# A change to a kernel

A Trainium2 kernel in raw Bass. Each change is traced through the code before it is run; then its result is given, and at the end why.

## The inputs

The reference program's inputs, by name, type and shape:

~~~text
L0_attn_x: float32 [2, 1024, 512]
L0_attn_ln_gamma: float32 [512]
L0_attn_ln_beta: float32 [512]
L0_attn_W_in: float32 [512, 8]
L0_attn_b_in: float32 [8]
L0_attn_decay_logit: float32 [8]
L0_attn_W_out: float32 [8, 512]
L0_attn_b_out: float32 [512]
L0_attn_D_skip: float32 [512]
L0_attn_W_down: float32 [512, 8]
L0_attn_b_down: float32 [8]
L0_attn_W_up: float32 [8, 512]
L0_attn_b_up: float32 [512]
L0_ffn_W1: float32 [2048, 512]
L0_ffn_W2: float32 [512, 2048]
L0_ffn_W3: float32 [2048, 512]
L1_attn_W_qkv: float32 [1536, 512]
L1_attn_b_qkv: float32 [1536]
L1_attn_W_out: float32 [512, 512]
L1_attn_b_out: float32 [512]
L1_ffn_w_gate: float32 [512, 2048]
L1_ffn_w_up: float32 [512, 2048]
L1_ffn_w_down: float32 [2048, 512]
~~~

## The kernel

This version passes the check below. Parts that the changes do not touch are left out, as marked.

~~~python
from contextlib import ExitStack
from dataclasses import dataclass
import concourse.bass as bass
from concourse import mybir
F32 = mybir.dt.float32
F32R = mybir.dt.float32r
BF16 = mybir.dt.bfloat16
ALU = mybir.AluOpType
ACT = mybir.ActivationFunctionType
AX_X = mybir.AxisListType.X
P = 128
B, S, D = 2, 1024, 512
T = B * S
NT = T // P
KD = D // P
# ... lines 16 to 18 left out
W = 512
TT = T // W
HEADS, E = 16, 32
VC = 2 * E + 1
EPS = 1e-5
def alloc(nc, ctx):
    sems = []
    def sb(name, shape, dt=F32):
        return ctx.enter_context(nc.sbuf_tensor(name, shape, dt))
    def ps(name, shape, dt=F32):
        return ctx.enter_context(nc.psum_tensor(name, shape, dt))
    def sem(name):
        sems.append(nc.alloc_semaphore(name))
        return sems[-1]
    ctx.callback(lambda: sems and nc.clear_and_free_semaphores(sems))
    return sb, ps, sem
def phase(nc, program, *args):
    program(nc, *args)
    nc.all_engine_barrier()
class Tally:
    def __init__(self, sem):
        self.sem, self.n = sem, 0
# ... lines 41 to 56 left out
def layer_zero(nc, t, ident, x_hi, x_lo, spare, half_turned, parked, raw_at, ahead):
# ... lines 58 to 64 left out
    Q = NT // QUARTERS
# ... lines 66 to 69 left out
    with ExitStack() as ctx:
        sb, ps, named = alloc(nc, ctx)
        def sem(name):
            return named("z_" + name)
# ... lines 74 to 80 left out
        at = nc.sbuf_base
# ... lines 82 to 98 left out
        stack = nc.alloc_sbuf_tensor_at("state_stack", [P, W], F32R, offset=late + 16 * D)
# ... lines 100 to 118 left out
        both = sb("both", [P, 2 * R])
# ... lines 120 to 124 left out
        rest = sb("rest", [P, NT, R])
# ... lines 126 to 140 left out
        turned, x_round, x_split = sem("turned"), sem("x_round"), sem("x_split")
# ... lines 142 to 159 left out
        block = ctx.enter_context(nc.Block())
# ... lines 161 to 341 left out
        def _(pe):
            def turn(q, k, bank):
                if k == 0:
                    pe.wait_ge(n1_done, Q * q + Q)
                for j in range(J):
                    mm = pe.transpose(bank[:, j * P:(j + 1) * P], n1[q][:, j, k * P:(k + 1) * P], ident[:, :])
                mm.then_inc(turned, 1)
# ... lines 349 to 402 left out
            def turn_wide():
                pe.wait_ge(low_kept, QUARTERS)
                for k in range(KD):
                    mm = pe.transpose(p_side[0:R + 1, 1, k * P:(k + 1) * P], wide_t[:, k, 0:R + 1], ident[:, :])
                mm.then_inc(setup_done, 1)
            def hidden(u, c, j):
# ... lines 409 to 417 left out
                for k in range(KD):
                    pe.matmul(acc[:, c % 2], gu_hi[:, c, j, k], x_hi[:, t, k], start=(k == 0), stop=False)
                    pe.matmul(acc[:, c % 2], gu_hi[:, c, j, k], x_lo[:, t, k], start=False, stop=False)
                    mm = pe.matmul(acc[:, c % 2], gu_lo[:, c, j, k], x_hi[:, t, k], start=False, stop=(k == KD - 1))
                mm.then_inc(done, 1)
            def output(u, j):
# ... lines 424 to 429 left out
                for c in range(NC):
                    pe.matmul(p_out[:, j % 2], h_hi[:, u % 2, c, rows], d_hi[:, c], start=(c == 0), stop=False)
                    pe.matmul(p_out[:, j % 2], h_hi[:, u % 2, c, rows], d_lo[:, c], start=False, stop=False)
                    mm = pe.matmul(p_out[:, j % 2], h_lo[:, u % 2, c, rows], d_hi[:, c], start=False, stop=(c == NC - 1))
                mm.then_inc(out_done, 1)
            def turn_u(q):
# ... lines 436 to 441 left out
                for j in range(J):
                    mm = pe.transpose(p_side[0:R + 1, 0, j * P:(j + 1) * P], u_tok[:, Q * q + j], ident[:, :])
                mm.then_inc(u_turned, 1)
            def widen(q, j):
                if j == 0:
                    pe.wait_ge(s_split, q + 1)
                    for i in range(J):
                        mm = pe.matmul(p_side[:, 0, R * i:R * i + R], stack[0:64 + R + 1, i * P:(i + 1) * P],
# ... lines 450 to 461 left out
            def turn_hf(q):
                pe.wait_ge(hf_done, q + 1)
                pe.wait_ge(x2_done, Q * q + 3)
                for j in range(J):
                    mm = pe.transpose(p_side[0:R + 1, 1, j * P:(j + 1) * P], hf[:, j], ident[:, :])
# ... lines 467 to 535 left out
            def turn_last(q, k, bank):
# ... lines 537 to 546 left out
                for j in range(J):
                    mm = pe.transpose(bank[:, j * P:(j + 1) * P], res[:, Q * q + j, k * P:(k + 1) * P], ident[:, :])
                mm.then_inc(turned, 1)
            def project(m):
# ... lines 551 to 555 left out
                for k in range(KD):
                    pe.matmul(ahead.bank[:, m], ahead.hi[:, i, k], x_hi[:, q, k], start=(k == 0), stop=False)
                    pe.matmul(ahead.bank[:, m], ahead.hi[:, i, k], x_lo[:, q, k], start=False, stop=False)
                    mm = pe.matmul(ahead.bank[:, m], ahead.lo[:, i, k], x_hi[:, q, k], start=False, stop=(k == KD - 1))
# ... lines 560 to 590 left out
        def _(act):
# ... lines 592 to 755 left out
        def _(dve):
# ... lines 757 to 817 left out
            def row(o, n):
# ... lines 819 to 882 left out
            def stack_hf_rest(q):
                dve.wait_ge(hf_round, 2 * q + 2)
                dve.tensor_tensor(stack[64:64 + R + 1], p_side[0:R + 1, 1], stack[0:R + 1].bitcast(F32),
                                  ALU.subtract).then_inc(hf_split, 1)
            def add_up(i):
# ... lines 888 to 890 left out
                dve.tensor_tensor(res[:, i], res[:, i], p_side[:, i % 2], ALU.add).then_inc(up_added, 1)
            def product(u, c):
# ... lines 893 to 895 left out
                dve.tensor_tensor(h, h, p_up[:, c % 2], ALU.mult).then_inc(hid_done, 1)
            def lo(u, c):
                dve.wait_ge(hi_done, NC * u + c + 1)
                dve.tensor_tensor(h_lo[:, u % 2, c], hid[:, u % 2, c], h_hi[:, u % 2, c].bitcast(F32),
                                  ALU.subtract).then_inc(lo_done, 1)
            def add(u, j):
# ... lines 902 to 909 left out
                dve.tensor_tensor(r, r, p_out[:, j % 2], ALU.add).then_inc(added, 1)
# ... lines 911 to 922 left out
            for u in range(UNITS):
# ... lines 924 to 980 left out
                for j in range(J):
                    if u >= 1:
                        add(u - 1, j)
# ... lines 984 to 993 left out
            last_moments(2)
            rsqrt(11, quarter(2), mean_neg)
            for j in range(J):
                add(UNITS - 1, j)
                dve.wait_ge(added, J * (UNITS - 1) + j + 1)
                dve.bn_stats(stats[:, 3 * Q + j], res[:, 3 * Q + j]).then_inc(step.up(), 1)
            aggregate(3)
            add_eps(quarter(3))
# ... lines 1002 to 1017 stand in the diff
    QUADS = HEADS // 4
    QK = 2 * B * 2
    BANKS = 4
    with ExitStack() as ctx:
        sb, ps, sem = alloc(nc, ctx)
        raw_w, w_hi, w_lo = ahead.raw, ahead.hi, ahead.lo
        raw_v = sb("raw_v", [P, KD, D])
        v_hi = sb("v_hi", [P, KD, D], F32R)
        v_lo = sb("v_lo", [P, KD, D], F32R)
        bias, scale, consts = ahead.bias, ahead.scale, ahead.consts
        pair_bias = sb("pair_bias", [P, 2])
        one = sb("one", [P, 1])
        val = sb("val", [P, 2, W])
        qk = [sb("qk0", [P, 2, S], F32R), qk_parts]
# ... lines 1032 to 1038 stand in the diff
        qk_rounded, qk_split, v_rounded, v_split = sem("qk_rounded"), sem("qk_split"), sem("v_rounded"), sem("v_split")
        mask_f = sb("mask_f", [P, 2, P])
        mask_loaded, first_loaded = sem("mask_loaded"), sem("first_loaded")
        v_stored = [sem(f"v_stored{i}") for i in range(BANKS)]
        wv_loaded, wv_rounded, wv_split, v_done = sem("wv_loaded"), sem("wv_rounded"), sem("wv_split"), sem("v_done")
        block = ctx.enter_context(nc.Block())
        @block.sync
        def _(sp):
            def load_w(quad, i, first=False):
                if not first:
                    sp.wait_ge(w_split[i], quad)
                sp.dma_start(raw_w[:, i], wqk[quad, i]).then_inc(w_loaded[i], 16)
            def body(it, last):
                if not last:
                    for i in range(2):
                        load_w(it + 1, i)
                for n in range(4):
                    sp.wait_ge(qk_split, QK * it + 2 * n + 2)
                    sp.dma_start(qk_dram[4 * it + n].rearrange("h p n -> p h n"), qk[n % 2][:].bitcast(F32))\
                        .then_inc(qk_stored[n % 2], 16)
            for k in range(KD):
                sp.dma_start(raw_v[:, k], wv[:, k]).then_inc(wv_loaded, 16)
            body(0, False)
            for m in range(NT):
                if m == 0:
                    sp.wait_ge(one_set, 2)
                sp.wait_ge(v_split, m + 1)
                b, tb = divmod(m, S // P)
                to = v_dram.rearrange("(q b) p n -> b p q n", b=B)[b, :, :, tb * 4 * VC:(tb + 1) * 4 * VC]
                sp.dma_start(to, v[:, m % BANKS].rearrange("p q h c -> p q (h c)").bitcast(F32))\
                    .then_inc(v_stored[m % BANKS], 16)
# ... lines 1070 to 1076 stand in the diff
            for b in range(B):
                load_values(sp, v_first, v_dram, 0, b, first_loaded)
            with sp.Fori(1, QUADS - 1) as it:
                body(it, False)
            body(QUADS - 1, True)
            sp.wait_ge(qk_stored[0], 16 * 2 * QUADS)
            sp.wait_ge(first_loaded, 2 * STACKS + 16 * B)
        @block.gpsimd
        def _(pool):
            def split_w(quad, i, first=False):
                pool.wait_ge(w_loaded[i], 16 * (quad + 1))
                if not first:
                    pool.wait_ge(job_done, QK * (quad - 1) + 2 * i + 6)
                pool.tensor_tensor(w_hi[:, i].rearrange("p k m -> p (k m)"), raw_w[:, i].rearrange("p k m -> p (k m)"),
                                   one[:, :].to_broadcast([P, D]), ALU.mult).then_inc(w_rounded[i], 1)
                pool.wait_ge(w_rounded[i], quad + 1)
                pool.tensor_tensor(w_lo[:, i], raw_w[:, i], w_hi[:, i].bitcast(F32), ALU.subtract).then_inc(w_split[i], 1)
            pool.memset(one[:], 1.0).then_inc(one_set, 1)
            pool.memset(v[:, :, :, :, 2 * E:].bitcast(F32), 1.0).then_inc(one_set, 1)
            pool.wait_ge(one_set, 2)
            for k in range(KD):
                pool.wait_ge(wv_loaded, 16 * KD)
# ... lines 1099 to 1104 stand in the diff
        @block.tensor
        def _(pe):
            def body(it, first):
                for m in range(BANKS if first else 0, QK):
                    i, t = m // 2 % 2, 2 * (m // 4) + m % 2
                    if m in (0, 2):
                        pe.wait_ge(w_split[i], it + 1)
                    pe.wait_ge(job_used, QK * it + m + 1 - BANKS)
                    for k in range(KD):
                        for y, (w, x) in enumerate(((w_hi, x_hi), (w_hi, x_lo), (w_lo, x_hi))):
                            mm = pe.matmul(p_job[:, m % BANKS], w[:, i, k], x[:, t, k], start=(k + y == 0),
                                           stop=(k == KD - 1 and y == 2))
                    mm.then_inc(job_done, 1)
            body(0, True)
            pe.wait_ge(wv_split, KD)
            for m in range(NT):
                if m >= BANKS:
                    pe.wait_ge(v_split, m + 1 - BANKS)
                for k in range(KD):
                    for y, (w, x) in enumerate(((v_hi, x_hi), (v_hi, x_lo), (v_lo, x_hi))):
                        mm = pe.matmul(p_v[:, m % BANKS], x[:, m // 4, k, m % 4 * P:(m % 4 + 1) * P], w[:, k], start=(k + y == 0),
                                       stop=(k == KD - 1 and y == 2))
                mm.then_inc(v_done, 1)
            with pe.Fori(1, QUADS) as it:
                body(it, False)
        @block.scalar
        def _(act):
            def body(it, first):
                for m in range(QK):
                    i = m // 2 % 2
                    act.wait_ge(job_done, QK * it + m + 1)
                    if m in (0, 2):
                        act.wait_ge(w_biased[i], it + 1)
                    if not (first and m < 2):
                        act.wait_ge(qk_split, QK * it + m - 1)
                    act.activation(val[:, m % 2], p_job[:, m % BANKS], ACT.Identity, bias=pair_bias[:, i:i + 1],
                                   scale=scale[:, 0:1]).then_inc(job_used, 1)
            act.wait_ge(consts, 32)
            body(0, True)
            for m in range(NT):
                act.wait_ge(v_done, m + 1)
                if m >= BANKS:
                    act.wait_ge(v_stored[m % BANKS], 16 * (m // BANKS))
                act.activation(v[:, m % BANKS, :, :, 0:E], p_v[:, m % BANKS].rearrange("p (q h e) -> p q h e", q=QUADS, h=4),
                               ACT.Copy).then_inc(v_rounded, 1)
            with act.Fori(1, QUADS) as it:
                body(it, False)
        @block.vector
        def _(dve):
            def body(it, first):
                for m in range(QK):
                    if m in (0, 2):
                        i = m // 2
                        if not first:
                            dve.wait_ge(job_used, QK * (it - 1) + m + 6)
                        dve.tensor_copy(pair_bias[:, i:i + 1], bias[:, bass.ds(2 * it + i, 1)]).then_inc(w_biased[i], 1)
                    part = m % 2
                    dve.wait_ge(job_used, QK * it + m + 1)
                    if part == 0 and not (first and m < 4):
                        dve.wait_ge(qk_stored[m // 2 % 2], 16 * (2 * it + m // 4))
                    hi, lo = (qk[m // 2 % 2][:, half, part * W:(part + 1) * W] for half in range(2))
                    dve.tensor_copy(hi, val[:, m % 2]).then_inc(qk_rounded, 1)
                    dve.wait_ge(qk_rounded, QK * it + m + 1)
                    dve.tensor_tensor(lo, val[:, m % 2], hi.bitcast(F32), ALU.subtract).then_inc(qk_split, 1)
            dve.wait_ge(consts, 32)
            dve.tensor_scalar(bias[:], bias[:], scale[:, 0:1], None, ALU.mult).then_inc(scale_done, 1)
            dve.wait_ge(scale_done, 1)
            body(0, True)
            for m in range(NT):
                dve.wait_ge(v_rounded, m + 1)
                dve.tensor_tensor(v[:, m % BANKS, :, :, E:2 * E], p_v[:, m % BANKS].rearrange("p (q h e) -> p q h e", q=QUADS, h=4),
                                  v[:, m % BANKS, :, :, 0:E].bitcast(F32), ALU.subtract).then_inc(v_split, 1)
            dve.wait_ge(mask_loaded, 16)
# ... lines 1178 to 1184 stand in the diff
    HB = B * 4
# ... lines 1186 to 1224 stand in the diff
            if count > 0:
# ... lines 1226 to 1353 stand in the diff
def layer_end(nc, t, x_at, x_hi, x_lo, raw, raw_in, o_stored, o_dram, sum_dram, inv_dram, parked, out):
    UNITS = TT * NG
    J = W // P
    QUADS = HEADS // 4
    FLAT = KD * P
    with ExitStack() as ctx:
        sb, ps, named = alloc(nc, ctx)
        def sem(name):
            return named("e_" + name)
# ... lines 1363 to 1367 left out
        at = nc.sbuf_base
        sb("e_hid_slab", [P, 2 * NC * W])
        hid = nc.alloc_sbuf_tensor_at("e_hid", [P, 2, NC, W], F32, offset=at)
        h_lo = nc.alloc_sbuf_tensor_at("e_h_lo", [P, 2, NC, W], F32R, offset=at)
# ... lines 1372 to 1374 left out
        top = sb("top", [P, 2, W])
        less = sb("less", [P, 2, W])
        first = sb("first", [P, 2, W], BF16)
        both = sb("both2", [P, 2, W], BF16)
        vote = sb("vote", [P, 2, W], BF16)
        bias = sb("v_bias_sb", [P, QUADS])
        b_row = sb("bo_row", [P, D])
        inv_t = sb("inv_t", [P, HEADS * T // P])
        size = 4 * KD * W
        place = [(x_at + q * size, x_at + (TT + q) * size) for q in range(TT)]
        wo_hi, wo_lo = (nc.alloc_sbuf_tensor_at(n, [P, QUADS, D], F32R, offset=place[0][i]) for i, n in enumerate(("wo_hi", "wo_lo")))
        place = place[1:] + [(gu_at, gu_at + size)]
        o_sum, o_half = ([nc.alloc_sbuf_tensor_at(f"{n}{q}", [P, QUADS, W], F32, offset=place[q][i]) for q in range(TT)]
# ... lines 1388 to 1397 left out
        stored = [sem(f"stored{q}") for q in range(TT)]
# ... lines 1399 to 1404 left out
        block = ctx.enter_context(nc.Block())
# ... lines 1406 to 1411 left out
        LAST = [("unit", u) for u in range(UNITS - 1)] + [("rows", 0), ("unit", UNITS - 1)] + [("rows", q) for q in range(1, TT)]
# ... lines 1413 to 1420 left out
        def _(sp):
# ... lines 1422 to 1438 left out
            def load_inv(n):
                q, quad = divmod(n, QUADS)
# ... lines 1441 to 1447 left out
            def load_o(q):
                sp.wait_ge(up_done, free_after(q))
                for half, to in enumerate((o_sum[q], o_half[q])):
                    sp.dma_start(to[:], o_dram[:, half, :, q * W:(q + 1) * W].rearrange("q p t -> p q t")).then_inc(o_in[q], 16)
            def store(q):
                for j in range(0, J, 2):
                    a = slice(J * q + j, J * q + j + 2)
                    sp.wait_ge(added, J * turn_of["rows", q] + j + 2)
                    sp.dma_start(rows[:, a], res[:, a]).then_inc(stored[q], 16)
            sp.dma_start(bias[:], t["v_bias"]).then_inc(const_in, 16)
# ... lines 1458 to 1462 left out
            for semaphore in o_stored:
                sp.wait_ge(semaphore, 32 * (2 * HEADS * B // len(o_stored)))
            sp.dma_start(inv_t[:], sum_dram.rearrange(flat, k=2)).then_inc(sums_in, 16)
# ... lines 1466 to 1489 left out
        def _(pool):
            step = Tally(pool_step)
            def split(k, hi, lo):
# ... lines 1493 to 1528 left out
        def _(pe):
            def hidden(u, c):
                n, g, x = NC * u + c, u // TT, u % TT
                for j, (acc, done) in enumerate(((p_gate, gate_done), (p_up, up_done))):
# ... lines 1533 to 1536 left out
                    for k in range(KD):
                        pe.matmul(acc[:, c % 2], gu_hi[:, c, j, k], x_hi[:, x, k], start=(k == 0), stop=False)
                        pe.matmul(acc[:, c % 2], gu_hi[:, c, j, k], x_lo[:, x, k], start=False, stop=False)
                        mm = pe.matmul(acc[:, c % 2], gu_lo[:, c, j, k], x_hi[:, x, k], start=False, stop=(k == KD - 1))
                    mm.then_inc(done, 1)
            def output(n, j):
                what, u = LAST[n]
# ... lines 1544 to 1559 left out
                for c in range(NC):
                    pe.matmul(bank(n, j), hi[:, c, rows], w_hi[:, c], start=(c == 0), stop=False)
                    pe.matmul(bank(n, j), hi[:, c, rows], w_lo[:, c], start=False, stop=False)
                    mm = pe.matmul(bank(n, j), lo[:, c, rows], w_hi[:, c], start=False, stop=(c == NC - 1))
# ... lines 1564 to 1574 left out
        def _(act):
            def silu(u, c):
                n = NC * u + c
                act.wait_ge(gate_done, n + 1)
                if u >= 2:
                    act.wait_ge(out_done, J * (u - 1))
                act.activation(hid[:, u % 2, c], p_gate[:, c % 2], ACT.Silu).then_inc(silu_done, 1)
                act.wait_ge(hid_done, n + 1)
                if n >= 2:
                    act.wait_ge(compared, 3 * (n // 2))
                act.activation(mag[:, c % 2], hid[:, u % 2, c], ACT.Abs).then_inc(mag_done, 1)
            def round_rows(q, quad):
                act.wait_ge(divided, QUADS * q + quad + 1)
                act.activation(o_hi[q][:, quad], o_sum[q][:, quad], ACT.Identity,
                               bias=bias[:, quad:quad + 1]).then_inc(o_round, 1)
            for u in range(UNITS):
                for c in range(1 if u == 1 else 0, NC):
                    silu(u, c)
                    if u == UNITS - 1:
                        if c == 0:
                            act.wait_ge(const_in, 32)
                        round_rows(0, c)
                if u == 0:
                    silu(1, 0)
                for c in range(NC):
                    act.wait_ge(kept, NC * u + c + 1)
                    act.activation(h_hi[:, u % 2, c], hid[:, u % 2, c], ACT.Copy).then_inc(hi_done, 1)
            for q in range(1, TT):
                for quad in range(QUADS):
                    round_rows(q, quad)
        @block.vector
        def _(dve):
# ... lines 1607 to 1613 left out
            def choose(u):
# ... lines 1615 to 1625 left out
                dve.tensor_tensor(first[:, 0], first[:, 0], lead, ALU.subtract).then_inc(step.up(), 1)
                dve.tensor_tensor(first[:, 1], first[:, 1], lead, ALU.add).then_inc(step.up(), 1)
                dve.wait_ge(step.sem, step.n)
                for c, (votes, op, bound) in enumerate(((vote[:, 0], ALU.is_ge, 1.0), (first[:, 0], ALU.is_le, 0.0),
                                                        (vote[:, 1], ALU.is_ge, 1.0), (first[:, 1], ALU.is_le, 0.0))):
                    dve.scalar_tensor_tensor(hid[:, s, c], votes, bound, hid[:, s, c], op, ALU.mult).then_inc(kept, 1)
            def product(u, c):
# ... lines 1633 to 1635 left out
                dve.tensor_tensor(hid[:, s, c], hid[:, s, c], p_up[:, c % 2], ALU.mult).then_inc(hid_done, 1)
            def keep_low(u):
                s = u % 2
                for c in range(NC):
                    dve.wait_ge(hi_done, NC * u + c + 1)
                    dve.tensor_tensor(h_lo[:, s, c], hid[:, s, c], h_hi[:, s, c].bitcast(F32),
                                      ALU.subtract).then_inc(lo_done, 1)
            def add(n):
                what, u = LAST[n]
                for j in range(J):
# ... lines 1646 to 1651 left out
                    dve.tensor_tensor(res[:, i], res[:, i], bank(n, j), ALU.add).then_inc(added, 1)
            def divide(q, quad):
                n = QUADS * q + quad
                dve.wait_ge(inv_in[n % RING], 16 * 4 * (n // RING + 1))
                dve.wait_ge(summed, n + 1)
                dve.tensor_tensor(o_sum[q][:, quad], o_sum[q][:, quad], raw[:, n % RING], ALU.mult).then_inc(divided, 1)
            def keep_rest(q, quad):
                dve.wait_ge(o_round, QUADS * q + quad + 1)
                dve.scalar_tensor_tensor(o_lo[q][:, quad], o_sum[q][:, quad], bias[:, quad:quad + 1],
                                         o_hi[q][:, quad].bitcast(F32), ALU.add, ALU.subtract).then_inc(o_split, 1)
# ... lines 1662 to 1695 left out
def two_layers(nc, t, out):
    half_turned = nc.dram_tensor("w2_half_turned", [HID // P, P, D], F32, kind="Internal").ap()
    parked = nc.dram_tensor("res_parked", [T, D], F32, kind="Internal").ap()
    qk_dram = nc.dram_tensor("qk_parked", [HEADS // 2 * B, 2, P, S], F32, kind="Internal").ap()
    v_dram = nc.dram_tensor("v_parked", [HEADS // 4 * B, P, 4 * S // P * VC], F32, kind="Internal").ap()
    o_dram = nc.dram_tensor("o_parked", [HEADS // 4, 2, P, T], F32, kind="Internal").ap()
    sum_dram = nc.dram_tensor("sum_parked", [HEADS, 4, W], F32, kind="Internal").ap()
    inv_dram = nc.dram_tensor("inv_parked", [HEADS, 4, W], F32, kind="Internal").ap()
    with ExitStack() as ctx:
        sb, _, _ = alloc(nc, ctx)
        ident = sb("ident", [P, P])
        at = nc.sbuf_base
        x_hi = sb("x_hi", [P, TT, KD, W], F32R)
        x_lo = sb("x_lo", [P, TT, KD, W], F32R)
        spare = [at + 4 * KD * (T - W), at + 4 * KD * (2 * T - W)]
        handed = alloc(nc, ctx)[2]
        qk_bias, qk_scale = sb("qk_bias", [P, HEADS // 2]), sb("qk_scale", [P, 56])
        raw0_at = nc.sbuf_base
        sb("raw0_slab", [P, 3 * KD * P])
        w_at = nc.sbuf_base + 4 * (KD * P + KD * W + 8 * S)
        early = ctx.enter_context(ExitStack())
        ahead = Ahead(nc.alloc_sbuf_tensor_at("raw_w", [P, 2, KD, P], F32, offset=raw0_at),
# ... lines 1718 to 1722 left out
        phase(nc, layer_zero, t, ident, x_hi, x_lo, spare, half_turned, parked, raw0_at, ahead)
# ... lines 1724 to 1726 left out
        o_stored = [handed(f"o_stored{i}") for i in range(4)]
# ... lines 1728 to 1731 left out
        with ExitStack() as middle:
            sb1 = alloc(nc, middle)[0]
            o_at = nc.sbuf_base
            o_both = sb1("o_both", [VC, len(o_stored), W])
            qk_parts = nc.alloc_sbuf_tensor_at("qk1", [P, 2, S], F32R, offset=o_at)
            stack = sb1("stack", [P, 2, 2, 2, S], F32R)
            assert nc.sbuf_base == w_at
            sb1("w_slab", [P, 4 * KD * P])
            v = sb1("v", [P, B, S // P, 4, VC], F32R)
            mask = sb1("mask", [P, 2, P], BF16)
# ... lines 1742 to 1748 stand in the diff
    import numpy as np
    a = {n: np.asarray(v) for n, v in inputs.items()}
    l0 = {n[8:]: v for n, v in a.items() if n.startswith("L0_attn_")}
    f32 = np.float32
    def by_chunk(w):
        return w.reshape(KD, P, -1).transpose(1, 0, 2).reshape(P, -1)
    def in_order(w):
        return w.reshape(KD, P, 8, 16, 16).transpose(3, 1, 0, 4, 2).reshape(NG, NC, P, KD, P)
# ... lines 1757 to 1759 left out
    while hadamard.shape[0] < P:
        hadamard = np.block([[hadamard, hadamard], [hadamard, -hadamard]])
    turns = np.stack([hadamard, np.kron(hadamard[:16, :16], np.eye(8, dtype=f32))], 1)
    w_qkv, b_qkv = a["L1_attn_W_qkv"], a["L1_attn_b_qkv"]
    quads = HEADS // 4
    qk = w_qkv.T.reshape(KD, P, 3, quads, 2, 2 * E)[:, :, :2].transpose(3, 4, 1, 0, 2, 5)
    v = w_qkv.T.reshape(KD, P, 3, D)[:, :, 2].transpose(1, 0, 2)
    qk_scale = np.ones((P, 1), f32)
    qk_scale[:2 * E] = f32(1) / np.sqrt(f32(E))
# ... lines 1769 to 1806 left out
~~~

## The check

Each version is built for the chip and then run in the instruction-level simulator with its race detector on. The run must end, and the outputs must be finite and agree with the reference within bounds. A version can fail by a data race, a semaphore race, a deadlock, NaN or inf, wrong values, a read of memory that it has not written, or a refusal by the build. The simulator fills memory that was never written with NaN and refuses most reads of bytes that still belong to an earlier tile.

## Change 1, to the kernel above

~~~diff
--- before.py
+++ after.py
@@ -1002,16 +1002,16 @@
             rsqrt(12, quarter(3), mean_neg)
             x_rest(2, 1)
             x_rest(3, 1)
-STACKS = 16 * 16
-def load_stack(sp, stack, qk_dram, it, n, stacked):
-    here = qk_dram[4 * it + n]
-    for a in range(2):
-        for what in range(2):
-            r = 2 * E * what + E * a
-            for block in range(4):
-                half = block // 2 if what == 0 else block % 2
-                sp.dma_start(stack[E * block:E * block + E, n % 2, a, what].bitcast(F32),
-                             here[half, r:r + E, :]).then_inc(stacked, 16)
+STACKS = 16 * 6
+def load_stack(sp, slot, qk_dram, pair, stacked):
+    for what in range(2):
+        load_part(sp, slot, qk_dram, pair, what, stacked)
+def load_part(sp, slot, qk_dram, pair, what, stacked):
+    r = 2 * E * what
+    for block in range(3):
+        half = block // 2 if what == 0 else block % 2
+        sp.dma_start(slot[E * block:E * block + E, :, what].bitcast(F32),
+                     qk_dram[pair][half, r:r + 2 * E, :].rearrange("(a e) n -> e a n", a=2)).then_inc(stacked, 16)
 def load_values(sp, v, v_dram, quad, b, loaded):
     sp.dma_start(v[:, b].rearrange("p t a c -> p (t a c)").bitcast(F32), v_dram[B * quad + b]).then_inc(loaded, 16)
 def project_qkv(nc, wqk, wv, masks, x_hi, x_lo, qk_dram, v_dram, stack, v_first, mask, ahead, qk_parts, qk_stored):
@@ -1032,7 +1032,7 @@
         v = sb("v_out", [P, BANKS, QUADS, 4, VC], F32R)
         p_job = ahead.bank
         p_v = ps("p_v", [P, BANKS, D])
-        one_set, scale_done = sem("one_set"), sem("scale_done")
+        one_set, scale_done, keys_set = sem("one_set"), sem("scale_done"), sem("keys_set")
         w_loaded, w_rounded, w_split, job_done = ahead.loaded, ahead.rounded, ahead.split, ahead.done
         w_biased = [sem(f"w_biased{i}") for i in range(2)]
         job_used = sem("job_used")
@@ -1070,7 +1070,7 @@
                 if m in (5, 11):
                     for i in range(2):
                         sp.wait_ge(qk_stored[i], 32)
-                    load_stack(sp, stack, qk_dram, 0, m // 6, first_loaded)
+                    load_stack(sp, stack[:, m // 6], qk_dram, m // 6, first_loaded)
             sp.dma_start(mask_f[:], masks).then_inc(mask_loaded, 16)
             for i in range(BANKS):
                 sp.wait_ge(v_stored[i], 16 * NT // BANKS)
@@ -1099,6 +1099,10 @@
                 pool.tensor_scalar(v_hi[:, k], raw_v[:, k], 1.0, 0.0, ALU.mult, ALU.add).then_inc(wv_rounded, 1)
                 pool.wait_ge(wv_rounded, k + 1)
                 pool.tensor_tensor(v_lo[:, k], raw_v[:, k], v_hi[:, k].bitcast(F32), ALU.subtract).then_inc(wv_split, 1)
+            pool.wait_ge(wv_split, KD)
+            for n in range(2):
+                pool.memset(stack[3 * E:3 * E + 1, n, :, 1].bitcast(F32), 1.0).then_inc(keys_set, 1)
+                pool.wait_ge(keys_set, n + 1)
             with pool.Fori(1, QUADS) as quad:
                 for i in range(2):
                     split_w(quad, i)
@@ -1178,7 +1182,7 @@
             dve.tensor_copy(mask[:], mask_f[:])
             with dve.Fori(1, QUADS) as it:
                 body(it, False)
-def attention(nc, mask, stack, v, ident, qk_dram, v_dram, o_dram, sum_dram, o_both, o_stored, qk_last, load_next):
+def attention(nc, mask, stack, v, qk_dram, v_dram, o_dram, sum_dram, o_both, o_stored, qk_last, load_next):
     G = 2
     QB = 4
     QUADS = HEADS // 4
@@ -1186,39 +1190,47 @@
     ROWS = QB * G
     BL = 12
     TB = 3
+    PB = 5
     PT = 6
+    K3 = 3 * E
     OS = len(o_stored)
-    AHEAD, BEHIND = 2, 1
+    AHEAD = 2
+    OWN = (1, 4, 6, 8)
     ORDER = {
-        "tensor": [("weigh", 10, -1), ("weigh", 11, -1), ("turn", 3, 0), ("score", 1, 1), ("turn", 4, 0),
-                   ("score", 2, 1), ("turn", 5, 0), ("weigh", 0, 0), ("turn", 6, 0), ("weigh", 1, 0),
-                   ("score", 3, 1), ("turn", 7, 0), ("turn", 8, 0), ("score", 4, 1), ("weigh", 2, 0),
-                   ("weigh", 3, 0), ("turn", 9, 0), ("score", 5, 1), ("turn", 10, 0), ("weigh", 4, 0),
-                   ("weigh", 5, 0), ("score", 6, 1), ("turn", 11, 0), ("weigh", 6, 0), ("turn", 0, 1),
-                   ("score", 7, 1), ("weigh", 7, 0), ("turn", 1, 1), ("turn", 2, 1), ("weigh", 8, 0),
-                   ("score", 0, 2), ("weigh", 9, 0)],
-        "scalar": [("round", 2, 0), ("exp", 0, 1), ("round", 3, 0), ("read_o", 1, -1), ("round", 4, 0),
-                   ("round", 5, 0), ("exp", 1, 1), ("exp", 2, 1), ("round", 6, 0), ("round", 7, 0),
-                   ("exp", 3, 1), ("round", 8, 0), ("read_o", 0, 0), ("exp", 4, 1), ("round", 9, 0),
-                   ("exp", 5, 1), ("round", 10, 0), ("round", 11, 0), ("round", 0, 1), ("exp", 6, 1),
-                   ("round", 1, 1), ("exp", 7, 1)],
-        "vector": [("rest", 1, 0), ("top", 0, 1), ("rest", 2, 0), ("rest", 3, 0), ("top", 1, 1),
-                   ("top", 2, 1), ("rest", 4, 0), ("rest", 5, 0), ("top", 3, 1), ("rest", 6, 0),
-                   ("rest", 7, 0), ("top", 4, 1), ("rest", 8, 0), ("top", 5, 1), ("rest", 9, 0),
-                   ("top", 6, 1), ("rest", 10, 0), ("rest", 11, 0), ("top", 7, 1), ("rest", 0, 1)],
+        "tensor": [("weigh", 0, 0), ("weigh", 1, 0), ("score", 5, 1), ("weigh", 2, 0), ("weigh", 3, 0), ("turned", 6, 0),
+                   ("score", 6, 1), ("turned", 7, 0), ("turned", 8, 0), ("weigh", 4, 0), ("weigh", 5, 0), ("score", 7, 1),
+                   ("score", 0, 2), ("turned", 9, 0), ("turned", 10, 0), ("turned", 11, 0), ("weigh", 6, 0),
+                   ("weigh", 7, 0), ("turned", 0, 1), ("score", 1, 2), ("score", 2, 2), ("turned", 1, 1),
+                   ("turned", 2, 1), ("weigh", 8, 0), ("weigh", 9, 0), ("score", 3, 2), ("weigh", 10, 0),
+                   ("weigh", 11, 0), ("score", 4, 2), ("turned", 3, 1), ("turned", 4, 1), ("turned", 5, 1)],
+        "scalar": [("exp", 3, 0), ("exp", 4, 0), ("round", 3, 0), ("exp", 5, 0), ("round", 5, 0), ("read_o", 0, 0),
+                   ("exp", 6, 0), ("exp", 7, 0), ("exp", 8, 0), ("round", 7, 0), ("exp", 9, 0), ("exp", 10, 0),
+                   ("round", 9, 0), ("exp", 11, 0), ("round", 10, 0), ("round", 11, 0), ("exp", 0, 1),
+                   ("round", 0, 1), ("exp", 1, 1), ("exp", 2, 1), ("round", 2, 1), ("read_o", 1, 0)],
+        "vector": [("top", 4, 1), ("rest", 2, 0), ("rest", 3, 0), ("top", 5, 1), ("rest", 5, 0), ("top", 6, 1),
+                   ("rest", 7, 0), ("top", 7, 1), ("top", 0, 2), ("rest", 9, 0), ("top", 1, 2), ("top", 2, 2),
+                   ("rest", 10, 0), ("rest", 11, 0), ("rest", 0, 1), ("top", 3, 2)],
+        "gpsimd": [("divide", 4, 0), ("divide", 6, 0), ("divide", 8, 0), ("divide", 1, 1)],
+        "sync": [("place", 4, 1), ("store", 0, 0), ("values", 0, 0), ("place", 5, 1), ("place", 6, 1), ("place", 7, 1),
+                 ("stack", 2, 0), ("place", 0, 2), ("place", 1, 2), ("place", 2, 2), ("place", 3, 2), ("store", 1, 0)],
     }
     with ExitStack() as ctx:
         sb, ps, sem = alloc(nc, ctx)
-        prob = sb("prob", [P, 2, ROWS * (ROWS + 1) // 2 * P])
-        top = sb("row_top", [P, ROWS])
+        third = sb("stack_third", [P, 2, 2, S], F32R)
+        prob = sb("prob", [P, PB, W])
+        top = sb("row_top", [P, 2, ROWS], F32R)
         pt_hi = sb("pt_hi", [P, PT, W], F32R)
         pt_lo = sb("pt_lo", [P, PT, W], F32R)
         p_score = ps("p_score", [P, 2, S])
         p_turn = ps("p_turn", [P, TB, W])
         p_o = ps("p_o", [P, W])
-        stacked = [sem(f"stacked{i}") for i in range(2)]
-        scored, topped, exped = sem("scored"), sem("topped"), sem("exped")
-        turned, rounded, split, weighted = sem("turned"), sem("rounded"), sem("split"), sem("weighted")
+        slots = [stack[:, 0], stack[:, 1], third[:]]
+        stacked = [sem(f"stacked{i}") for i in range(3)]
+        scored, topped, turned, exped = sem("scored"), sem("topped"), sem("turned"), sem("exped")
+        placed = [sem(f"placed{g}") for g in range(G)]
+        rounded, split, weighted = sem("rounded"), sem("split"), sem("weighted")
+        own_rounded, own_split = sem("own_rounded"), sem("own_split")
+        ones_set = sem("ones_set")
         o_read = sem("o_read")
         v_loaded = [sem(f"v_loaded{b}") for b in range(B)]
         def wait(engine, semaphore, count):
@@ -1226,128 +1238,155 @@
                 engine.wait_ge(semaphore, count)
         def width_of(r):
             return (r + 1) * P
-        def row_at(h, r, c0, c1):
-            at = r * (r + 1) // 2 * P
-            return prob[:, h % 2, at + c0:at + c1]
         def place_of(h):
-            return h // 4, h // 2 % 2, h % 2
+            return h // 4 % 2, h // 2 % 2, h % 2
+        def slot_of(h):
+            return slots[h // 2 % 3]
         def block_of(j):
             g, kb = (0, j) if j < QB else (1, j - QB)
             return g, kb, max(0, kb - QB * g) * P
+        def owned(n):
+            return len(OWN) * (n // BL) + sum(j <= n % BL for j in OWN)
+        def wait_split(engine, n):
+            if n >= 0:
+                if n % BL in OWN:
+                    engine.wait_ge(own_split, owned(n))
+                else:
+                    engine.wait_ge(split, n + 1 - owned(n))
         def run(steps, order):
-            def heads(it, hs):
-                for h in hs:
-                    for step, n, ahead in order:
-                        head = h + ahead
-                        if not 0 <= head < HB * QUADS:
-                            continue
-                        steps[step](it + head // HB, head % HB, n)
-            heads(0, range(-AHEAD, HB * QUADS + BEHIND))
+            for h in range(-AHEAD, HB * QUADS):
+                for step, n, ahead in order:
+                    if 0 <= h + ahead < HB * QUADS:
+                        steps[step](h + ahead, n)
         block = ctx.enter_context(nc.Block())
         @block.sync
         def _(sp):
-            def next_stack(it, n):
-                sp.wait_ge(scored, 2 * ROWS * (4 * it + n - 1))
-                load_stack(sp, stack, qk_dram, it, n, stacked[n % 2])
-            def next_values(quad, b):
-                sp.wait_ge(weighted, HB * BL * quad + (b - 1) * (HB * BL // 2))
-                load_values(sp, v, v_dram, quad, b, v_loaded[b])
-            def store_o(it, h, g):
+            def next_stack(h, n):
+                pair = h // 2 + n
+                if pair < HEADS:
+                    wait(sp, turned, 2 * BL * (pair - 2))
+                    load_part(sp, slots[pair % 3], qk_dram, pair, h % 2, stacked[pair % 3])
+                if h == HB * (QUADS - 1):
+                    load_next(sp)
+            def next_values(h, n):
+                quad, at = divmod(h, HB)
+                if at == 0 and quad:
+                    sp.wait_ge(weighted, HB * BL * quad)
+                    load_values(sp, v, v_dram, quad, 1, v_loaded[1])
+                if at == 4 and quad + 1 < QUADS:
+                    sp.wait_ge(weighted, HB * BL * quad + HB * BL // 2)
+                    load_values(sp, v, v_dram, quad + 1, 0, v_loaded[0])
+            def place(h, r):
+                sp.wait_ge(topped, ROWS * h + r + 1)
+                if r % QB == 0:
+                    wait(sp, placed[r // QB], 16 * QB * h)
+                sp.dma_start(slot_of(h)[K3:K3 + 1, h % 2, 0, r * P:(r + 1) * P].bitcast(F32),
+                             top[:, h % 2, r:r + 1].bitcast(F32)).then_inc(placed[r // QB], 16)
+            def store(h, g):
                 b, pr, a = place_of(h)
-                sp.wait_ge(o_read, G * (HB * it + h) + g + 1)
-                row, t0 = E * (2 * pr + a), b * S + g * W
-                stored = o_stored[(G * h + g) % OS]
-                sp.dma_start(o_dram[it, :, row:row + E, t0:t0 + W], o_both[0:2 * E, (G * h + g) % OS]).then_inc(stored, 16)
-                sp.dma_start(sum_dram[TT * it + G * b + g, row // E:row // E + 1], o_both[2 * E:VC, (G * h + g) % OS])\
-                    .then_inc(stored, 16)
-            def body(it, first, last):
-                for h in range(HB):
-                    for g in range(G):
-                        store_o(it, h, g)
-                    n = h // 2 + 2
-                    if h % 2 == 0 and not (last and n >= 4):
-                        next_stack(it + n // 4, n % 4)
-                    if h == 0 and not first:
-                        next_values(it, 1)
-                    if h == 4 and not last:
-                        next_values(it + 1, 0)
+                sp.wait_ge(o_read, G * h + g + 1)
+                row, t0, i = E * (2 * pr + a), b * S + g * W, (G * h + g) % OS
+                sp.dma_start(o_dram[h // HB, :, row:row + E, t0:t0 + W], o_both[0:2 * E, i]).then_inc(o_stored[i], 16)
+                sp.dma_start(sum_dram[TT * (h // HB) + G * b + g, row // E:row // E + 1], o_both[2 * E:VC, i])\
+                    .then_inc(o_stored[i], 16)
             sp.wait_ge(*qk_last)
-            for it in range(QUADS - 1):
-                body(it, it == 0, False)
-            load_next(sp)
-            body(QUADS - 1, False, True)
+            run({"stack": next_stack, "values": next_values, "place": place, "store": store}, ORDER["sync"])
         @block.tensor
         def _(pe):
-            def score(it, h, r):
-                pair, a = h // 2, h % 2
-                if r == 0 and a == 0:
-                    wait(pe, stacked[pair % 2], STACKS * (2 * it + pair // 2))
-                wait(pe, exped, ROWS * (HB * it + h) + r - 1)
-                q = stack[:, pair % 2, a, 0, r * P:(r + 1) * P]
+            def stacked_for(h):
+                if h % 2 == 0 and h >= 4:
+                    pe.wait_ge(stacked[h // 2 % 3], STACKS * (h // 6 - (0 if h // 2 % 3 == 2 else 1) + 1))
+            def score(h, r):
+                if r == 0:
+                    stacked_for(h)
+                wait(pe, topped, ROWS * h + r - 1)
+                both = slot_of(h)[0:K3, h % 2]
                 for c0 in range(0, width_of(r), W):
                     c1 = min(width_of(r), c0 + W)
-                    pe.matmul(p_score[:, r % 2, c0:c1], q, stack[:, pair % 2, a, 1, c0:c1], start=True,
+                    pe.matmul(p_score[:, r % 2, c0:c1], both[:, 0, r * P:(r + 1) * P], both[:, 1, c0:c1], start=True,
                               stop=c1 < width_of(r))
                 pe.matmul(p_score[:, r % 2, r * P:(r + 1) * P], mask[:, 1], mask[:, 0], start=False,
                           stop=True).then_inc(scored, 1)
-            def turn(it, h, j):
+            def turned_score(h, j):
                 g, kb, c0 = block_of(j)
                 if kb == 0:
-                    pe.wait_ge(exped, ROWS * (HB * it + h) + QB * (g + 1))
-                wait(pe, split, BL * (HB * it + h) + j - TB + 1)
-                for i in range(c0 // P, QB):
-                    mm = pe.transpose(p_turn[:, (BL * h + j) % TB, i * P:(i + 1) * P],
-                                      row_at(h, QB * g + i, kb * P, (kb + 1) * P), ident[:, :])
+                    pe.wait_ge(placed[g], 16 * QB * (h + 1))
+                if (h, j) == (4, 0):
+                    pe.wait_ge(ones_set, 1)
+                wait(pe, exped, BL * h + j - TB + 1)
+                both = slot_of(h)[0:K3 + 1, h % 2]
+                to = p_turn[:, (BL * h + j) % TB]
+                mm = pe.matmul(to[:, c0:W], both[:, 1, kb * P:(kb + 1) * P], both[:, 0, g * W + c0:(g + 1) * W], start=True,
+                               stop=kb < QB * g)
+                if kb >= QB * g:
+                    mm = pe.matmul(to[:, c0:c0 + P], mask[:, 0], mask[:, 1], start=False, stop=True)
                 mm.then_inc(turned, 1)
-            def weigh(it, h, j):
+            def weigh(h, j):
                 b, pr, a = place_of(h)
                 g, kb, c0 = block_of(j)
                 if j == 0 and h % 4 == 0:
-                    wait(pe, v_loaded[b], 16 * it)
+                    wait(pe, v_loaded[b], 16 * (h // HB))
                 if kb == 0:
-                    wait(pe, o_read, G * (HB * it + h) + g)
-                pe.wait_ge(split, BL * (HB * it + h) + j + 1)
+                    wait(pe, o_read, G * h + g)
+                wait_split(pe, BL * h + j)
                 lhs = v[:, b, kb, 2 * pr + a]
                 slot = (BL * h + j) % PT
                 pe.matmul(p_o[0:VC, c0:W], lhs, pt_hi[:, slot, c0:W], start=(kb == 0), stop=False)
                 pe.matmul(p_o[0:VC, c0:W], lhs, pt_lo[:, slot, c0:W], start=False,
                           stop=(j in (QB - 1, BL - 1))).then_inc(weighted, 1)
-            run({"engine": pe, "score": score, "turn": turn, "weigh": weigh}, ORDER["tensor"])
+            run({"score": score, "turned": turned_score, "weigh": weigh}, ORDER["tensor"])
         @block.scalar
         def _(act):
-            def exp(it, h, r):
-                b, pr, a = place_of(h)
-                act.wait_ge(topped, ROWS * (HB * it + h) + r + 1)
-                wait(act, turned, BL * (HB * it + h - 2) + (r + 1 if r < QB else QB + r + 1))
-                act.activation(row_at(h, r, 0, width_of(r)), p_score[:, r % 2, 0:width_of(r)], ACT.Exp,
-                               bias=top[:, r:r + 1]).then_inc(exped, 1)
-            def round_block(it, h, j):
+            def exp(h, j):
                 g, kb, c0 = block_of(j)
-                act.wait_ge(turned, BL * (HB * it + h) + j + 1)
-                wait(act, weighted, BL * (HB * it + h) + j - PT + 1)
-                act.activation(pt_hi[:, (BL * h + j) % PT, c0:W], p_turn[:, (BL * h + j) % TB, c0:W],
-                               ACT.Copy).then_inc(rounded, 1)
-            def read_o(it, h, g):
-                act.wait_ge(weighted, BL * (HB * it + h) + (BL if g else QB))
-                if (it, h, g) == (0, 0, 0):
+                n = BL * h + j
+                act.wait_ge(turned, n + 1)
+                wait_split(act, n - PB)
+                act.activation(prob[:, n % PB, c0:W], p_turn[:, n % TB, c0:W], ACT.Exp).then_inc(exped, 1)
+            def round_block(h, j):
+                g, kb, c0 = block_of(j)
+                n = BL * h + j
+                act.wait_ge(exped, n + 1)
+                wait(act, weighted, n - PT + 1)
+                act.activation(pt_hi[:, n % PT, c0:W], prob[:, n % PB, c0:W], ACT.Copy).then_inc(rounded, 1)
+            def read_o(h, g):
+                act.wait_ge(weighted, BL * h + (BL if g else QB))
+                if (h, g) == (0, 0):
                     act.wait_ge(*qk_last)
-                wait(act, o_stored[(G * h + g) % OS], 32 * (G * HB // OS * it + (G * h + g) // OS))
-                act.activation(o_both[:, (G * h + g) % OS], p_o[0:VC, :], ACT.Copy).then_inc(o_read, 1)
-            run({"engine": act, "exp": exp, "round": round_block, "read_o": read_o}, ORDER["scalar"])
+                i = (G * h + g) % OS
+                wait(act, o_stored[i], 32 * ((G * h + g) // OS))
+                act.activation(o_both[:, i], p_o[0:VC, :], ACT.Copy).then_inc(o_read, 1)
+            run({"exp": exp, "round": round_block, "read_o": read_o}, ORDER["scalar"])
         @block.vector
         def _(dve):
-            def top_row(it, h, r):
-                dve.wait_ge(scored, ROWS * (HB * it + h) + r + 1)
-                wait(dve, exped, ROWS * (HB * it + h - 1) + r + 1)
-                dve.tensor_reduce(top[:, r:r + 1], p_score[:, r % 2, 0:width_of(r)], AX_X, ALU.max,
+            def top_row(h, r):
+                dve.wait_ge(scored, ROWS * h + r + 1)
+                if r % QB == 0:
+                    wait(dve, placed[r // QB], 16 * QB * (h - 1))
+                dve.tensor_reduce(top[:, h % 2, r:r + 1], p_score[:, r % 2, 0:width_of(r)], AX_X, ALU.max,
                                   negate=True).then_inc(topped, 1)
-            def rest(it, h, j):
+            def rest(h, j):
                 g, kb, c0 = block_of(j)
-                slot = (BL * h + j) % PT
-                dve.wait_ge(rounded, BL * (HB * it + h) + j + 1)
-                dve.tensor_tensor(pt_lo[:, slot, c0:W], p_turn[:, (BL * h + j) % TB, c0:W], pt_hi[:, slot, c0:W].bitcast(F32),
+                n = BL * h + j
+                dve.wait_ge(rounded, n + 1 - owned(n))
+                dve.tensor_tensor(pt_lo[:, n % PT, c0:W], prob[:, n % PB, c0:W], pt_hi[:, n % PT, c0:W].bitcast(F32),
                                   ALU.subtract).then_inc(split, 1)
-            run({"engine": dve, "top": top_row, "rest": rest}, ORDER["vector"])
+            run({"top": top_row, "rest": rest}, ORDER["vector"])
+        @block.gpsimd
+        def _(pool):
+            def divide(h, j):
+                g, kb, c0 = block_of(j)
+                n = BL * h + j
+                pool.wait_ge(exped, n + 1)
+                wait(pool, weighted, n - PT + 1)
+                pool.tensor_scalar(pt_hi[:, n % PT, c0:W], prob[:, n % PB, c0:W], 1.0, 0.0, ALU.mult, ALU.add)\
+                    .then_inc(own_rounded, 1)
+                pool.wait_ge(own_rounded, owned(n))
+                pool.tensor_tensor(pt_lo[:, n % PT, c0:W], prob[:, n % PB, c0:W], pt_hi[:, n % PT, c0:W].bitcast(F32),
+                                   ALU.subtract).then_inc(own_split, 1)
+            pool.memset(third[K3:K3 + 1, :, 1].bitcast(F32), 1.0).then_inc(ones_set, 1)
+            pool.wait_ge(ones_set, 1)
+            run({"divide": divide}, ORDER["gpsimd"])
 RING = 4
 def gate_up_block(t, k):
     return t["wgu1"][k // 8, k % 8 // 2][:, k % 2].rearrange("p k m -> p (k m)")
@@ -1742,7 +1781,7 @@
             phase(nc, project_qkv, t["wqk"], t["wv"], t["masks"], x_hi, x_lo, qk_dram,
                   v_dram, stack, v, mask, ahead, qk_parts, qk_stored)
             early.close()
-            phase(nc, attention, mask, stack, v, ident, qk_dram, v_dram, o_dram, sum_dram, o_both, o_stored,
+            phase(nc, attention, mask, stack, v, qk_dram, v_dram, o_dram, sum_dram, o_both, o_stored,
                   (qk_stored[1], 16 * 2 * HEADS // 4), load_first_blocks)
         phase(nc, layer_end, t, at, x_hi, x_lo, raw, raw_in, o_stored, o_dram, sum_dram, inv_dram, parked, out)
 def lay_out(inputs):
~~~

### Trace

1. Hunks in order.
- `STACKS` becomes 96. `load_stack` becomes two `load_part` calls of three DMAs each, writing rows 0..95 of a slot.
- The projection gains `keys_set`, passes `stack[:, m // 6]`, and memsets row 96 of the key half.
- `attention` drops `ident` and gains `third`. `prob` becomes five blocks, `top` becomes `[P, 2, 8]` F32R, and the semaphores `placed`, `own_rounded`, `own_split`, `ones_set` appear.
- The order tables and every step are rewritten. Transposes give way to a second score matmul into `p_turn`, with a `place` DMA for the row maximum and a `divide` step on GpSimd.
- The call site loses `ident`.

2. Loads. `slot[E*block:E*block+E, :, what]` is [32, 2, 1024], and the source `(a e) n -> e a n` over 64 rows has the same shape. Row `2*E*what + E*a + e` equals the removed `r`. Blocks 0, 1, 2 pair hi·hi, hi·lo, lo·hi; lo·lo is dropped, a term at the square of the rounding error. Two loads of 6·16 make 192, and the end wait `2 * STACKS + 16 * B` is 192 + 32. This matches.

3. Row 96. Does anyone overwrite the ones? `stack[3*E:3*E+1, n, :, 1]` is [1, 2, 1024], starts at partition 96, and is disjoint from rows 0..95. Later loads stop at row 95, and `place` writes only `what` = 0. The phase barrier orders the memset before attention. For `third`, first read by head 4, `if (h, j) == (4, 0): pe.wait_ge(ones_set, 1)` is the order. Scores read only `0:K3`.

4. Stack counts. At `h`, the pair is h//2+2, and parity picks the half loaded. Waits: h=4 (slot 2) 96·1; h=6 (slot 0) 96·(1-1+1); h=8 96; h=10 96·2; h=12 (slot 0) 96·2; h=30 (pair 15, slot 0) 96·5. Slot 0 is reloaded for pairs 3, 6, 9, 12, 15, five times. Reload of pair 3 waits `turned` ≥ 24, which is heads 0 and 1 finished. TensorE matmuls complete in order, so their earlier scores are finished too. Both halves' 96 must arrive, and the next load into that slot cannot begin until this pair is used, so no partial count is ambiguous.

5. `place`. Source [128, 1], destination [1, 128]: equal element counts with different shapes. The existing store already pairs `o_dram[..., row:row+E, ...]`, three dims, with a [64, 512] source, so count matching is what the visible builder use needs. Destination step is along one partition and source partitions are in dim 0, as the Trainium skill's page on DMA asks. `topped` ≥ 8h+r+1 orders the read. At r%4==0, `placed[r//4]` ≥ 64h holds back new increments until all older ones landed, so `turned_score`'s 64(h+1) is exact. `top_row` waits 64(h-1), heads up to h-2, before rewriting parity h%2. Row 96's former reader is head h-6, finished before this pair's load was issued.

6. PSUM. `p_score` 4 banks, `p_turn` 3, `p_o` 1: eight. Score r waits `topped` for r-2. `turned_score` n waits `exped` ≥ n-2, so exp n-3 is done, and exp is now the only reader. `start=True` covers c0:W in one bank; the diagonal mask then accumulates with operands swapped, the transpose of `mask[:, 1], mask[:, 0]`. For j=5, g=1, kb=1: no mask, stop true. For j=9: kb=5, c0=128, diagonal, masked. `weigh` at kb==0 waits `o_read`, which keeps ScalarE off `p_o`.

7. `prob` and `pt` slots. Exp n waits split of n-5. For n=6, n-5=1 is owned: `own_split` ≥ 1. For n=5: `split` ≥ 1. Non-owned rest already follows its round, so both readers are closed. Pt slot n%6 waits `weighted` ≥ n-5, for ScalarE and GpSimd alike. Rest at n=2 waits `rounded` ≥ 2 (rounds 0, 2); n=11 waits 12-4=8. `divide` waits `own_rounded` 1, 2, 3, 4, 5 for n=1, 4, 6, 8, 13. GpSimd's operands are all in SBUF.

8. Can the tables lock?
- h=-2: scores 0..4 and tops 0..3 of head 0, places 0..3.
- h=-1: scores 5..7; score 0 of head 1 needs `topped` 7 (top 6). Turned 0 needs `placed[0]` 64. Exp 0, round 0, exp 1, 2 follow; turned 3 needs exp 0, turned 5 needs exp 2. Vector's rest 0 needs round 0, after turned 0, which sits behind score 0 of head 1: met.
- h=0: weigh 2 and 3 need rests 2 and 3. Turned 8 needs exp 5, which needs rest 0. Weigh 4 needs `read_o` 0, which waits weighted 4 and sits after round 5. Score 0 of head 2 needs top 6 of head 1, after rest 5. Rest 7 needs round 7, after exp 8, which needs turned 9, just past that score.

9. Continuing h=0: turned 0 of head 1 needs exp 9, after round 7. Turned 2 needs exp 11, which needs own split 6 and round 9 with weighted 4. Weigh 9 needs rest 9; score 3 of head 2 needs top 1, right after it. Weigh 10 and 11 need rests 10 and 11, behind top 2, whose score came earlier. Turned 5 needs exp 2 of head 1, after round 0 with weighted 7. Turned 4 needs places 4..7 of head 1, behind store 0 (`o_read` 1), which is met. No cycle.

10. A middle and the last trip. h=8: `next_values` waits `weighted` 96, then loads b=1, awaited by head 12 at 16. h=12 waits 144 and loads b=0 for head 16 at 32. h=24 issues `load_next`; its body is left out. At h≥28 pairs reach 16 and are skipped. Steps past head 31 are skipped. Each `o_stored` ends at 32·16, as `layer_end` expects.

11. Space: `third` 16 KiB plus `prob` 10 KiB replaces 36 KiB, a shrink. A max reduction into F32R is a rounding of one value per query. That shift cancels between numerator and summed ones column, so values hold. The Trainium skill does not say whether a builder objects to that output dtype; a max does not accumulate.

12. Weighing: no failing place was found. The riskiest new access is the single-row `place` DMA read by the turned matmul, closed by `pe.wait_ge(placed[g], 16 * QB * (h + 1))`. Residual risk lies in builder rules for the reshaped DMA and the F32R reduction. The forecast is a pass.

Verdict before the run: it passes the check (chance of passing: 83 in 100).

### Result

The version passed the check. It also gave the right result on a Trainium2 chip.

## Why change 1 passed

A near version failed with a data race:

~~~text
RaceCondition: Serialization hazard (Pool instruction with Q7 core 6 writing SBUF partitions 96-111 then Pool instruction with Q7 core 0 writing SBUF partitions 96-111): the earlier instruction is Pool instruction #134 and engine Pool is only synchronized with Pool instructions through #133 when the current instruction issues; two Q7 cores both reading, or both writing, the same 16 SBUF partitions at the same time can corrupt data and hang the Pool engine (seen on trn2 hardware). Make the Pool engine wait for the earlier instruction's completion before it issues the current one.
Earlier instruction:
[cut]
~~~

From that version to this one:

~~~diff
--- before.py
+++ after.py
@@ -1033,5 +1033,5 @@
         p_job = ahead.bank
         p_v = ps("p_v", [P, BANKS, D])
-        one_set, scale_done = sem("one_set"), sem("scale_done")
+        one_set, scale_done, keys_set = sem("one_set"), sem("scale_done"), sem("keys_set")
         w_loaded, w_rounded, w_split, job_done = ahead.loaded, ahead.rounded, ahead.split, ahead.done
         w_biased = [sem(f"w_biased{i}") for i in range(2)]
@@ -1100,6 +1100,8 @@
                 pool.wait_ge(wv_rounded, k + 1)
                 pool.tensor_tensor(v_lo[:, k], raw_v[:, k], v_hi[:, k].bitcast(F32), ALU.subtract).then_inc(wv_split, 1)
+            pool.wait_ge(wv_split, KD)
             for n in range(2):
-                pool.memset(stack[3 * E:3 * E + 1, n, :, 1].bitcast(F32), 1.0)
+                pool.memset(stack[3 * E:3 * E + 1, n, :, 1].bitcast(F32), 1.0).then_inc(keys_set, 1)
+                pool.wait_ge(keys_set, n + 1)
             with pool.Fori(1, QUADS) as quad:
                 for i in range(2):
@@ -1384,4 +1386,5 @@
                                    ALU.subtract).then_inc(own_split, 1)
             pool.memset(third[K3:K3 + 1, :, 1].bitcast(F32), 1.0).then_inc(ones_set, 1)
+            pool.wait_ge(ones_set, 1)
             run({"divide": divide}, ORDER["gpsimd"])
 RING = 4
~~~

The easiest place to break was the new one-row memset on Pool. The settled rule for a Pool compute instruction counts its Q7 cores from the operand's start partition, so `stack[3 * E:3 * E + 1, n, :, 1]`, starting at partition 96, is core 0's work. A 128-partition instruction such as the `v_lo` `tensor_tensor` starts at 0 and gives partitions 96-111 to core 6.

In the near version the first memset followed the last `v_lo` write with no wait on it. `pool.wait_ge(wv_rounded, k + 1)` covered only the rounding before. The message reports this shape: core 6 writing 96-111, then core 0, with Pool synchronized through #133 while the earlier instruction is #134. That #134 is the last `v_lo` write is likely; the message does not name it.

`pool.wait_ge(wv_split, KD)` now closes that pair. `pool.wait_ge(keys_set, n + 1)` orders the memsets and completes both before `split_w`, whose full-height operands start at 0 again. `pool.wait_ge(ones_set, 1)` does the same between the memset of `third` and the first `divide`. Leaving out only one of these later waits was not run.

Different bytes do not help: the message's rule concerns two cores on the same 16 partitions. The GPSIMD page of the Trainium skill adds that consecutive Pool instructions are no barrier between cores.

The trace in hindsight. No step decided it: step 3 cleared row 96 by disjoint bytes and the phase barrier, and step 7 checked only Pool's counts and memory. Neither compared cores of neighbouring Pool instructions, and step 12 ranked the `place` DMA riskiest.

Step 8 is false in "exp 8, which needs turned 9, just past that score": `act.wait_ge(turned, n + 1)` is count 9, met by block 8, which is issued before score 7 and that score. Step 9 is false in "places 4..7 of head 1, behind store 0": `("place", 4, 1)` stands before `("store", 0, 0)`, so only 5..7 are behind it. Neither changes the absence of a cycle.

Step 10 rested on the left-out body of `load_next`. The pass settles the builder doubts about the reshaped DMA and the F32R maximum.

To carry over. When a change adds a Pool compute instruction whose operand starts at a nonzero partition, work out which Q7 core serves each 16-partition group in it and in its Pool neighbours on both sides. Where the cores differ on a shared group that both instructions read, or both write, look for a wait on the earlier instruction's completion or an explicit drain, even if the bytes are disjoint.
